# A change to a kernel

A Trainium2 kernel in Tile for eight cores. Each change is traced through the code before it is run; then its result is given, and at the end why.

## The inputs

From the reference program:

~~~python
kernel_name = 'mk_flamingo_gated_d1_seqx_r8_5dbd93'
~~~

The reference program's inputs, by name, type and shape, before any split over the cores:

~~~text
x: bfloat16 [8, 128, 256]
ctx_2048: bfloat16 [8, 128, 256]
g_xattn: bfloat16 [1]
g_ffn: bfloat16 [1]
L0_xattn_ssm_kernel: bfloat16 [16, 256]
L0_xattn_D: bfloat16 [16]
L0_ffn_w_norm: bfloat16 [256]
L0_ffn_w_router: bfloat16 [256, 32]
L0_ffn_w_gate: bfloat16 [32, 256, 176]
L0_ffn_w_up: bfloat16 [32, 256, 176]
L0_ffn_w_down: bfloat16 [32, 176, 256]
L0_ffn_sw_gate: bfloat16 [256, 704]
L0_ffn_sw_up: bfloat16 [256, 704]
L0_ffn_sw_down: bfloat16 [704, 256]
L0_ffn_w_shared_gate: bfloat16 [256, 1]
~~~

## The kernel

This version passes the check below.

~~~python
import numpy as np
import ml_dtypes
import concourse.bass as bass
from concourse import mybir
from concourse.libnrt import (
    PhysicalAddress,
    get_dma_mask_from_physical,
    logical_to_physical_core_id,
)
ACT = mybir.ActivationFunctionType
ALU = mybir.AluOpType
BF = mybir.dt.bfloat16
F32 = mybir.dt.float32
ALL8 = ("core_a", "core_b", "hbm")
NCORE = 8
P = 128
FR = mybir.dt.float32r
POOL = mybir.EngineType.Pool
SP = mybir.EngineType.SP
ACTE = mybir.EngineType.Activation
GROUP4 = ("core_b", "hbm")
def input_shard_spec():
    return {
        "x": (None, ALL8, None),
        "ctx_2048": (None, ALL8, None),
        "L0_xattn_ssm_kernel": (ALL8, None),
        "L0_xattn_D": (ALL8,),
        "L0_ffn_w_gate": (GROUP4, None, None),
        "L0_ffn_w_up": (GROUP4, None, None),
        "L0_ffn_w_down": (GROUP4, None, None),
    }
def _order_tables():
    b = np.arange(P) // 16
    r = np.arange(P) % 16
    before_b = b[:, None] < b[None, :]
    same_b = b[:, None] == b[None, :]
    before_r = r[:, None] < r[None, :]
    t = np.stack([before_b | (same_b & before_r), before_b | same_b, before_b], axis=1)
    return t.astype(np.float32).astype(ml_dtypes.bfloat16)
def kernel(tc, ins, outs):
    nc = tc.nc
    order_t = nc.inline_tensor(_order_tables(), name="order_tab")
    with (
        tc.sbuf_pool(name="sb", bufs=1) as sb,
        tc.psum_pool(name="ps", bufs=1) as ps,
        tc.tile_pool(name="dr", bufs=1, space=bass.MemoryType.DRAM) as dr,
    ):
        _body(tc, nc, ins, outs[0], sb, ps, order_t, dr)
def _arms(tc, engines):
    for arm in tc.SwitchCoreId(engines, n=128):
        chip = arm.logical - arm.logical % NCORE
        yield arm, arm.logical % NCORE, chip
def _to(arm, chip, rank):
    dst = logical_to_physical_core_id(chip + rank, arm.node_id_4)
    pa = PhysicalAddress.from_phys(dst)
    return pa, get_dma_mask_from_physical(arm.pa.phys, dst)
def _body(tc, nc, ins, out, sb, ps, order_t, dr):
    def S(shape, dt, name):
        return sb.tile(shape, dt, name=name)
    def bank(shape, dt=F32):
        return ps.tile(shape, dt, tag="bank", bufs=6, name="bank")
    def acc(shape, dt=F32):
        return ps.tile(shape, dt, tag="acc", bufs=2, name="acc")
    xin = S([P, 3, 2, P], BF, "xin")
    gm_all = S([P, NCORE, 64], BF, "gm_all")
    part_in = S([P, 3, 256], BF, "part_in")
    fin_dr = dr.tile([8, P, 256], BF, name="fin_dr")
    with tc.collective(
        replica_groups=[list(range(NCORE))],
        shared_outs=[xin[:], gm_all[:], part_in[:], fin_dr[:]],
        sems=6,
    ) as cc, tc.manual_schedule():
        _compute(tc, nc, ins, out, S, bank, acc, order_t, cc, xin, gm_all, part_in, fin_dr)
def _compute(tc, nc, ins, out, S, bank, acc, order_t, cc, xin, gm_all, part_in, fin_dr):
    s_x, s_g, s_f, s_f1, *s_p = cc.sems
    ksb = S([1, 2, P], BF, "ksb")
    d_sb = S([1, 2], BF, "d_sb")
    kpad = S([1, 256, 2], F32, "kpad")
    ctx_sb = S([P, 256], BF, "ctx_sb")
    x_sb = S([P, 256], BF, "x_sb")
    ta_bf = S([P, 2, P], BF, "ta_bf")
    ta = S([P, 2, P], FR, "ta")
    tb = S([P, P, 2], F32, "tb")
    ident = S([P, P], BF, "ident")
    ident32 = S([P, P], F32, "ident32")
    flip = S([P, P], BF, "flip")
    mhalf = S([P, 1], F32, "mhalf")
    warm = S([P, 512], BF, "warm")
    gts = S([P, 2], BF, "gts")
    tg = S([P, 2], F32, "tg")
    wn = S([P, 2], BF, "wn")
    wn32 = S([P, 2], F32, "wn32")
    wr = S([P, 2, 32], BF, "wr")
    wsg = S([P, 2, 1], BF, "wsg")
    rw = S([P, 2, 34], FR, "rw")
    order_sb = S([P, 3, P], BF, "order_sb")
    swg = S([P, 2, 704], BF, "swg")
    swu = S([P, 2, 704], BF, "swu")
    swd = S([P, 6, 256], BF, "swd")
    wg = S([P, 2, 8 * 176], BF, "wg")
    wu = S([P, 2, 8 * 176], BF, "wu")
    wd = S([P, 11, 256], BF, "wd")
    xT = S([P, 2, P], BF, "xT")
    xTr = S([P, 2, P], FR, "xTr")
    gm = S([P, 64], BF, "gm")
    part_out = S([P, 3, 256], BF, "part_out")
    fin = S([P, 256], BF, "fin")
    ksrc = ins["L0_xattn_ssm_kernel"]
    nc.sync.dma_start(out=ksb[:], in_=ksrc[:, 0:P].rearrange("(o h) l -> o h l", o=1))
    nc.scalar.dma_start(out=d_sb[:], in_=ins["L0_xattn_D"][:].rearrange("(o h) -> o h", o=1))
    nc.sync.dma_start(out=x_sb[:], in_=ins["x"][:, :, :].rearrange("b r l -> (b r) l"))
    nc.scalar.dma_start(out=ctx_sb[:], in_=ins["ctx_2048"][:, :, :].rearrange("b r l -> (b r) l"))
    wsrc = [
        (w[:].rearrange("p k (e f) -> p k e f", f=176)[:, k], ins[n][:, :, :].rearrange("e (p k) f -> p k e f", k=2)[:, k])
        for w, n in ((wg, "L0_ffn_w_gate"), (wu, "L0_ffn_w_up"))
        for k in range(2)
    ]
    k_ap = ksrc[:, :]
    nc.sync.dma_start(
        out=ta_bf[:], in_=bass.AP(k_ap.tensor, k_ap.offset + 1, [[1, P], [256, 2], [1, P]])
    )
    nc.sync.dma_start(out=wsrc[0][0][:, 0:4], in_=wsrc[0][1][:, 0:4])
    dum = S([1, 2], F32, "dum")
    nc.vector.memset(warm[:], 0.0)
    nc.vector.memset(dum[:], 0.0)
    nc.scalar.activation(dum[:, 0:1], dum[:, 1:2], ACT.Silu)
    nc.vector.memset(kpad[:, 0:P], 0.0)
    pid = nc.vector.partition_id()
    e0 = 8 * (pid % 4)
    w_at = []
    for d in range(4):
        reg = nc.vector.alloc_register(f"core{d}")
        if d:
            nc.vector.reg_alu(reg, pid, d, ALU.bitwise_xor)
        else:
            nc.vector.reg_mov(reg, pid)
        at = []
        for mul, add, top_val in ((8, 0, 56), (64, e0, 472)):
            r = nc.vector.alloc_register(f"at{d}_{mul}")
            nc.vector.reg_mul(r, reg, mul)
            if mul == 64:
                nc.vector.reg_add(r, r, add)
            at.append(nc.vector.snap(r, donate=True, min_val=0, max_val=top_val))
        w_at.append(at)
    nc.gpsimd.memset(ident32[:], 0.0)
    nc.gpsimd.affine_select(
        out=ident32[:], in_=ident32[:], compare_op=ALU.not_equal, fill=1.0, base=0,
        pattern=[[-1, P]], channel_multiplier=1,
    )
    nc.gpsimd.tensor_copy(ident[:], ident32[:])
    nc.gpsimd.memset(flip[:], 0.0)
    nc.gpsimd.affine_select(
        out=flip[:], in_=flip[:], compare_op=ALU.not_equal, fill=1.0, base=1 - P,
        pattern=[[1, P]], channel_multiplier=1,
    )
    nc.gpsimd.memset(mhalf[:], -0.5)
    def warm_up(n):
        wp = bank([P, 512])
        for _ in range(n):
            nc.tensor.matmul(wp[:], lhsT=warm[:, 0:P], rhs=warm[:], start=True, stop=True)
    def rsqrt(v, eps, nm):
        r = S([P, 1], F32, nm + "r")
        if eps is None:
            nc.gpsimd.tensor_tensor(r[:], v, mhalf[:], ALU.pow)
            return r
        t = S([P, 1], F32, nm + "t")
        nc.vector.tensor_scalar(t[:], v, eps, None, ALU.add)
        nc.gpsimd.tensor_tensor(r[:], t[:], mhalf[:], ALU.pow)
        return r
    nc.vector.tensor_copy(kpad[:, P:256].rearrange("o l h -> o h l"), ksb[:])
    nc.vector.tensor_add(kpad[:, P], ksb[:, :, 0], d_sb[:])
    p_ap = kpad[:]
    nc.sync.dma_start(
        out=tb[:].rearrange("m l h -> m (l h)"), in_=bass.AP(p_ap.tensor, p_ap.offset + 2 * P, [list(p_ap.ap[0]), [-2, P], [1, 2 * P]])
    )
    for i, n in enumerate(("g_xattn", "g_ffn")):
        nc.sync.dma_start(out=gts[:, i : i + 1], in_=ins[n][:].partition_broadcast(P))
    nc.sync.dma_start(out=wsrc[0][0][:, 4:8], in_=wsrc[0][1][:, 4:8])
    nc.sync.dma_start(out=wsrc[1][0], in_=wsrc[1][1])
    nc.sync.dma_start(out=wn[:], in_=ins["L0_ffn_w_norm"][:].rearrange("(p k) -> p k", k=2))
    nc.sync.dma_start(out=wr[:], in_=ins["L0_ffn_w_router"][:, :].rearrange("(p k) e -> p k e", k=2))
    nc.sync.dma_start(out=wsg[:], in_=ins["L0_ffn_w_shared_gate"][:, :].rearrange("(p k) e -> p k e", k=2))
    nc.sync.dma_start(out=wsrc[2][0], in_=wsrc[2][1])
    nc.sync.dma_start(out=wsrc[3][0], in_=wsrc[3][1])
    nc.sync.dma_start(out=order_sb[:], in_=order_t[:, :, :])
    mvq = S([P, 2], F32, "mvq")
    stq = S([P, 6], F32, "stq")
    nc.vector.bn_stats(stq[:], x_sb[:])
    nc.vector.bn_aggr(mvq[:], stq[:])
    rq = rsqrt(mvq[:, 1:2], 1e-5, "q")
    q_sb = S([P, 256], FR, "q_sb")
    nc.vector.tensor_scalar(q_sb[:], x_sb[:], mvq[:, 0:1], None, ALU.subtract)
    warm_up(7)
    kT = S([P, 2, P], BF, "kT")
    ktp = bank([P, 2, P], BF)
    for mc in range(2):
        nc.tensor.transpose(ktp[:, mc], ctx_sb[:, mc * P : (mc + 1) * P], ident[:])
    tap = bank([P, 2, P])
    nc.tensor.matmul(tap[:], lhsT=flip[:], rhs=ta_bf[:], start=True, stop=True)
    nc.vector.tensor_copy(kT[:], ktp[:])
    diagq = S([P, P], FR, "diagq")
    nc.scalar.activation(diagq[:], ident32[:], ACT.Copy, scale=rq[:])
    nc.scalar.copy(ta[:], tap[:])
    warm_up(3)
    kv = S([P, 2, 2, 512], FR, "kv")
    def products(eng, mc, h):
        kk = kT[:, mc].rearrange("p (b h i) -> p h b i", b=8, h=2)[:, h]
        eng.tensor_tensor(
            kv[:, mc, h].rearrange("p (b i j) -> p b i j", b=8, i=8),
            kk.unsqueeze(3).broadcast_to([P, 8, 8, 8]),
            kk.unsqueeze(2).broadcast_to([P, 8, 8, 8]),
            ALU.mult,
        )
    products(nc.vector, 0, 0)
    products(nc.gpsimd, 1, 0)
    products(nc.vector, 0, 1)
    products(nc.gpsimd, 1, 1)
    qtp = bank([P, 2, P])
    for lc in range(2):
        nc.tensor.matmul(qtp[:, lc], lhsT=q_sb[:, lc * P : (lc + 1) * P], rhs=diagq[:], start=True, stop=True)
    qT = S([P, 2, P], F32, "qT")
    nc.scalar.copy(qT[:], qtp[:])
    tbr = tb[:].bitcast(FR)
    z = S([P, 2, 8, P], FR, "z")
    identg = S([P, P], FR, "identg")
    xa = [acc([P, P]), acc([P, P])]
    cut = {(0, 0): (0, 8), (0, 1): (0, 4, 8), (1, 0): (0, 8), (1, 1): (0, 6, 8)}
    yps = {k: [bank([P, 8, j - i, 8]) for i, j in zip(c, c[1:])] for k, c in cut.items()}
    def conv(lc, h, mc):
        w = ta[:, h] if lc > mc else tbr[:, :, h]
        c = cut[lc, h]
        for y, i, j in reversed(list(zip(yps[lc, h], c, c[1:]))):
            rhs = kv[:, mc, h].rearrange("p (b ij) -> p b ij", b=8)[:, :, 8 * i : 8 * j]
            nc.tensor.matmul(y[:], lhsT=w, rhs=rhs, start=(mc == 0), stop=(mc == lc))
    def times_q(eng, lc, h, i0, i1):
        c = cut[lc, h]
        n = max(n for n in range(len(c) - 1) if c[n] <= i0)
        y = yps[lc, h][n][:, :, i0 - c[n] : i1 - c[n]]
        if eng is nc.gpsimd:
            y_sb = S([P, 8, i1 - i0, 8], F32, f"y{lc}{h}{i0}")
            nc.scalar.copy(y_sb[:], y)
            y = y_sb[:]
        eng.tensor_mul(
            z[:, lc].rearrange("p i (b h j) -> p h b i j", b=8, h=2)[:, h, :, i0:i1],
            y,
            qT[:, lc].rearrange("p (b h i) -> p h b i", b=8, h=2)[:, h, :, i0:i1]
            .unsqueeze(3).broadcast_to([P, 8, i1 - i0, 8]),
        )
    x1 = S([P, 2, P], F32, "x1")
    st1 = S([P, 2, 6], F32, "st1")
    mv1 = S([P, 2], F32, "mv1")
    def sum_i(lc, i0, i1):
        for i in range(i0, i1):
            nc.tensor.matmul(xa[lc][:], lhsT=z[:, lc, i], rhs=identg[:], start=False, stop=(i == 7))
    conv(0, 0, 0)
    conv(1, 0, 0)
    conv(0, 1, 0)
    conv(1, 0, 1)
    for lc in range(2):
        nc.tensor.matmul(
            xa[lc][:], lhsT=ident[:], rhs=x_sb[:, lc * P : (lc + 1) * P], start=True, stop=False
        )
    nc.scalar.activation(tg[:], gts[:], ACT.Tanh)
    nc.scalar.activation(identg[:], ident32[:], ACT.Copy, scale=tg[:, 0:1])
    times_q(nc.vector, 0, 0, 0, 4)
    times_q(nc.vector, 0, 1, 0, 4)
    times_q(nc.vector, 0, 0, 4, 8)
    times_q(nc.gpsimd, 0, 1, 4, 8)
    conv(1, 1, 0)
    conv(1, 1, 1)
    times_q(nc.gpsimd, 1, 1, 6, 8)
    sum_i(0, 0, 8)
    nc.gpsimd.tensor_copy(wn32[:], wn[:])
    nc.gpsimd.tensor_copy(rw[:, :, 0:32], wr[:])
    nc.gpsimd.tensor_copy(rw[:, :, 32:33], wsg[:])
    nc.gpsimd.tensor_copy(rw[:, :, 33:34], wsg[:])
    times_q(nc.vector, 1, 0, 0, 4)
    times_q(nc.vector, 1, 1, 0, 4)
    times_q(nc.vector, 1, 0, 4, 8)
    times_q(nc.vector, 1, 1, 4, 6)
    sum_i(1, 0, 8)
    nc.vector.bn_stats(st1[:, 0], xa[0][:])
    eps1 = 1e-11 / (1.0 + 1e-6)
    nc.vector.tensor_scalar(st1[:, 0, 2:3], st1[:, 0, 2:3], 256.0 * eps1, None, ALU.add)
    nc.scalar.copy(x1[:, 0], xa[0][:])
    nc.vector.bn_stats(st1[:, 1], xa[1][:])
    nc.vector.bn_aggr(mv1[:], st1[:])
    rs = rsqrt(mv1[:, 1:2], None, "s")
    x1f = x1[:].rearrange("p a l -> p (a l)")
    xc = S([P, 256], FR, "xc")
    diag = S([P, P], FR, "diag")
    for lc in range(2):
        nc.vector.tensor_scalar(xc[:, lc * P : (lc + 1) * P], xa[lc][:], mv1[:, 0:1], None, ALU.subtract)
    nc.scalar.copy(x1[:, 1], xa[1][:])
    nc.vector.tensor_scalar(diag[:], ident32[:], rs[:], (1.0 + 1e-6) ** -0.5, ALU.mult, ALU.mult)
    warm_up(6)
    for k in range(2):
        xnp = bank([P, P])
        nc.tensor.matmul(xnp[:], lhsT=xc[:, k::2], rhs=diag[:], start=True, stop=True)
        if k == 0:
            nc.scalar.activation(xT[:, k], xnp[:], ACT.Copy, scale=wn32[:, k : k + 1])
            xnp0 = xnp
        else:
            nc.vector.tensor_scalar(xT[:, k], xnp[:], wn32[:, k : k + 1], None, ALU.mult)
            nc.vector.tensor_scalar(xTr[:, 0], xnp0[:], wn32[:, 0:1], None, ALU.mult)
            nc.scalar.activation(xTr[:, k], xnp[:], ACT.Copy, scale=wn32[:, k : k + 1])
    for arm, me, chip in _arms(tc, [POOL]):
        for d in (1, 2, 3):
            pa, mask = _to(arm, chip, me ^ d)
            cc.remote_dma(
                xin[:, d - 1], xT[:], remote_sem=s_x, pid=pa.pnc, routing_id=pa.rid, dma_engine_mask=mask
            )
    cc.wait_inc(s_x, 48, acquire=[xin[:]])
    r1 = rsqrt(mv1[:, 1:2], 1e-5 - eps1, "r1")
    r1t = S([P, 1], F32, "r1t")
    nc.gpsimd.tensor_mul(r1t[:], r1[:], tg[:, 1:2])
    base = S([P, 256], F32, "base")
    nc.gpsimd.tensor_scalar(base[:], x1f, mv1[:, 0:1], r1t[:], ALU.subtract, ALU.mult)
    nc.gpsimd.tensor_add(base[:], base[:], x1f)
    h_own = S([P, 11, P], BF, "h_own")
    hs_own = S([P, 11, P], BF, "hs_own")
    hs = S([P, 11, 384], BF, "hs")
    h1 = S([P, 11, 384], BF, "h1")
    hw_own = S([P, 11, P], BF, "hw_own")
    hw = S([P, 11, 384], BF, "hw")
    wbc = S([P, 4, P], BF, "wbc")
    def own_mm(w, s0, s1):
        dst = bank([P, s1 - s0, P])
        for s in range(s0, s1):
            for k in range(2):
                nc.tensor.matmul(
                    dst[:, s - s0], lhsT=w[:, k, s::11], rhs=xT[:, k], start=(k == 0), stop=(k == 1)
                )
        return dst
    cuts = ((0, 4), (4, 8), (8, 11))
    own_g = [own_mm(wg, 0, 4)]
    lg = acc([P, 34])
    for k in range(2):
        nc.tensor.matmul(lg[:], lhsT=xTr[:, k], rhs=rw[:, k], start=(k == 0), stop=(k == 1))
    own_g += [own_mm(wg, *c) for c in cuts[1:]]
    own_u = [own_mm(wu, *c) for c in cuts]
    top = S([P, 8], F32, "top")
    nc.vector.max(top[:], lg[:, 0:32])
    nq = S([P, 1], F32, "nq")
    nc.vector.tensor_scalar(nq[:], top[:, 0:1], -0.25, None, ALU.mult)
    th = S([P, 32], F32, "th")
    nc.scalar.activation(th[:], lg[:, 0:32], ACT.Tanh, bias=nq[:], scale=0.25)
    ths = S([P, 1], F32, "ths")
    nc.scalar.activation(ths[:], lg[:, 32:33], ACT.Tanh, scale=0.5)
    nc.scalar.activation(hs_own[:, 0:4], own_g[0][:], ACT.Silu)
    nc.vector.tensor_scalar(gm[:, 32:64], lg[:, 0:32], top[:, 3:4], None, ALU.is_ge)
    den = S([P, 32], F32, "den")
    nc.vector.tensor_scalar(den[:], th[:], -1.0, 1.0, ALU.mult, ALU.add)
    nc.vector.reciprocal(den[:], den[:])
    rt = S([P, 32], F32, "rt")
    nc.vector.scalar_tensor_tensor(rt[:], th[:], 1.0, den[:], ALU.add, ALU.mult)
    ex = S([P, 32], F32, "ex")
    zs = S([P, 1], F32, "zs")
    nc.scalar.activation(ex[:], rt[:], ACT.Square, accum_out=zs[:])
    for (s0, s1), gp in zip(cuts[1:], own_g[1:]):
        nc.scalar.activation(hs_own[:, s0:s1], gp[:], ACT.Silu)
    nc.vector.tensor_mul(h_own[:, 0:4], own_u[0][:], hs_own[:, 0:4])
    rz = S([P, 1], F32, "rz")
    nc.vector.reciprocal(rz[:], zs[:])
    nc.vector.scalar_tensor_tensor(gm[:, 0:32], ex[:], rz[:], gm[:, 32:64], ALU.mult, ALU.mult)
    sg_tg = S([P, 1], F32, "sg_tg")
    i_g = cc.remote_dma_broadcast_einops(gm_all[:], gm[:], remote_sem=s_g, repeat="R p f -> S p R f")
    cc.wait_inc(s_g, i_g, acquire=[gm_all[:]])
    for (s0, s1), up in zip(cuts[1:], own_u[1:]):
        nc.vector.tensor_mul(h_own[:, s0:s1], up[:], hs_own[:, s0:s1])
    def gate_up(s, between=None):
        gp = bank([P, 3, P])
        for k in range(2):
            nc.tensor.matmul(gp[:], lhsT=wg[:, k, s::11], rhs=xin[:, :, k], start=(k == 0), stop=(k == 1))
        if between:
            between()
        up = bank([P, 3, P])
        for k in range(2):
            nc.tensor.matmul(up[:], lhsT=wu[:, k, s::11], rhs=xin[:, :, k], start=(k == 0), stop=(k == 1))
        nc.scalar.activation(hs[:, s], gp[:].rearrange("p a t -> p (a t)"), ACT.Silu)
        return up
    def times_up(s, up):
        nc.vector.tensor_mul(h1[:, s], up[:].rearrange("p a t -> p (a t)"), hs[:, s])
    def weigh(s, eng):
        eng.tensor_mul(hw[:, s], h1[:, s], wbc[:, 1:4].rearrange("p a t -> p (a t)"))
    for s in range(2):
        times_up(s, gate_up(s))
    mine = S([P, 8, 8], BF, "mine")
    nc.vector.tensor_copy(mine[:], gm_all[:, :, 32:64][:, :, bass.ds(e0, 8)])
    nc.gpsimd.memset(swd[0:64, 5, :], 0.0)
    nc.gpsimd.tensor_scalar(sg_tg[:], ths[:], 0.5, 0.5, ALU.mult, ALU.add)
    nc.gpsimd.tensor_mul(sg_tg[:], sg_tg[:], tg[:, 1:2])
    nc.gpsimd.tensor_copy(swg[0:1, 0, 0:1], mine[0:1, 0, 0:1])
    nc.sync.dma_start(out=swg[:], in_=ins["L0_ffn_sw_gate"][:, :].rearrange("(p k) f -> p k f", k=2))
    nc.sync.dma_start(out=swu[:], in_=ins["L0_ffn_sw_up"][:, :].rearrange("(p k) f -> p k f", k=2))
    nc.sync.dma_start(
        out=wd[:],
        in_=ins["L0_ffn_w_down"][:, :, :].rearrange("e f c -> (e f) c").rearrange("(n s) c -> n s c", s=11),
    )
    sd = ins["L0_ffn_sw_down"]
    nc.sync.dma_start(out=swd[:, 0:5, :], in_=sd[0:640, :].rearrange("(s p) c -> p s c", p=P))
    nc.sync.dma_start(out=swd[64:128, 5, :], in_=sd[640:704, :])
    times_up(2, gate_up(2))
    pos = acc([P, 8, 8])
    def positions():
        mms = [(0, slice(0, 8), None)]
        mms += [(1, slice(c + 1, 8), c) for c in range(7)]
        mms += [(2, slice(0, c), c) for c in range(1, 8)]
        for n, (t, cols, c) in enumerate(mms):
            rhs = mine[:] if c is None else mine[:, c : c + 1].broadcast_to([P, cols.stop - cols.start, 8])
            nc.tensor.matmul(
                pos[:, cols], lhsT=order_sb[:, t], rhs=rhs, start=(n == 0), stop=(n == len(mms) - 1)
            )
    up3 = gate_up(3, positions)
    w_exp = S([P, 4, 8, 16], BF, "w_exp")
    gmf = gm_all[:].rearrange("p c e -> p (c e)")
    posf = pos[:].rearrange("p c e -> p (c e)")
    for d, (p_at, g_at) in enumerate(w_at):
        nc.vector.scalar_tensor_tensor(
            w_exp[:, d],
            posf[:, bass.ds(p_at, 8)].unsqueeze(2).broadcast_to([P, 8, 16]),
            128.0,
            gmf[:, bass.ds(g_at, 8)].unsqueeze(2).broadcast_to([P, 8, 16]),
            ALU.is_lt,
            ALU.mult,
        )
    times_up(3, up3)
    up4 = gate_up(4)
    wbp = acc([P, 4, P])
    for d in range(4):
        nc.tensor.matmul(
            wbp[:, d], lhsT=w_exp[:, d].rearrange("p e f -> p (e f)"), rhs=ident[:], start=True, stop=True
        )
    nc.scalar.copy(wbc[:], wbp[:])
    times_up(4, up4)
    weigh(0, nc.vector)
    for s in range(1, 5):
        weigh(s, nc.gpsimd)
    for s in range(5, 11):
        times_up(s, gate_up(s))
        for i in {6: (5,), 7: (6,), 8: (7,), 9: (9,), 10: (10,)}.get(s, ()):
            weigh(i, nc.vector)
        if s == 8:
            weigh(8, nc.gpsimd)
    sh = S([P, 6, P], BF, "sh")
    shg = S([P, 6, P], BF, "shg")
    def shared(c0, c1):
        gp = bank([P, c1 - c0, P])
        up = bank([P, c1 - c0, P])
        for w, dst in ((swg, gp), (swu, up)):
            for c in range(c0, c1):
                f0 = min(128 * c, 576)
                for k in range(2):
                    nc.tensor.matmul(
                        dst[:, c - c0], lhsT=w[:, k, f0 : f0 + P], rhs=xT[:, k], start=(k == 0), stop=(k == 1)
                    )
        nc.scalar.activation(shg[:, c0:c1], gp[:], ACT.Silu)
        nc.vector.tensor_mul(sh[:, c0:c1], up[:], shg[:, c0:c1])
    for d in (1, 2, 3):
        ap = acc([P, 256])
        for n, s in enumerate((0, 1, 2, 5, 6, 3, 7, 4, 9, 8, 10)):
            nc.tensor.matmul(
                ap[:], lhsT=hw[:, s, (d - 1) * P : d * P], rhs=wd[:, s], start=(n == 0), stop=(n == 10)
            )
        nc.scalar.activation(part_out[:, d - 1], ap[:], ACT.Copy, scale=tg[:, 1:2])
        for arm, me, chip in _arms(tc, [POOL]):
            pa, mask = _to(arm, chip, me ^ d)
            cc.remote_dma(
                part_in[:, d - 1], part_out[:, d - 1], remote_sem=s_p[d // 3],
                pid=pa.pnc, routing_id=pa.rid, dma_engine_mask=mask,
            )
    cc.wait_inc(s_p[0], 32, acquire=[part_in[:, 0:2]])
    cc.wait_inc(s_p[1], 16, acquire=[part_in[:, 2]])
    nc.vector.tensor_mul(hw_own[:], h_own[:], wbc[:, 0:1].broadcast_to([P, 11, P]))
    shared(0, 4)
    shared(4, 6)
    acco = acc([P, 256])
    for s in range(11):
        nc.tensor.matmul(acco[:], lhsT=hw_own[:, s], rhs=wd[:, s], start=(s == 0), stop=(s == 10))
    for d in range(3):
        nc.gpsimd.tensor_add(base[:], base[:], part_in[:, d])
    for j in range(2):
        cols = slice(j * P, j * P + P)
        nc.vector.scalar_tensor_tensor(base[:, cols], acco[:, cols], tg[:, 1:2], base[:, cols], ALU.mult, ALU.add)
    shp = [bank([P, P]), bank([P, P])]
    for j, sp in enumerate(shp):
        cols = slice(j * P, j * P + P)
        for c in range(6):
            nc.tensor.matmul(sp[:], lhsT=sh[:, c], rhs=swd[:, c, cols], start=(c == 0), stop=(c == 5))
        nc.vector.scalar_tensor_tensor(fin[:, cols], sp[:], sg_tg[:], base[:, cols], ALU.mult, ALU.add)
    for arm, me, chip in _arms(tc, [POOL, SP, ACTE]):
        if me != 0:
            pa, mask = _to(arm, chip, 0)
            cc.remote_dma(
                fin_dr[:, 16 * me : 16 * me + 16, :], fin[:], remote_sem=(s_f, s_f1)[me // 4],
                pid=pa.pnc, routing_id=pa.rid, dma_engine_mask=mask,
            )
            continue
        nc.sync.dma_start(out=out[:, 0:16, :], in_=fin[:])
        for ranks, sem, eng in ((range(4, 8), s_f1, nc.sync), (range(1, 4), s_f, nc.scalar)):
            n = sum(
                get_dma_mask_from_physical(
                    logical_to_physical_core_id(chip + r, arm.node_id_4), arm.pa.phys
                ).bit_count()
                for r in ranks
            )
            rows = slice(16 * ranks[0], 16 * ranks[-1] + 16)
            cc.wait_inc(sem, n, acquire=[fin_dr[:, rows]])
            eng.dma_start(out=out[:, rows, :], in_=fin_dr[:, rows])
~~~

## The check

Each version is built for the chip and then run in the instruction-level simulator with its race detector on. The run must end, and the outputs must be finite and agree with the reference within bounds. A version can fail by a data race, a semaphore race, a deadlock, NaN or inf, wrong values, a read of memory that it has not written, or a refusal by the build. The simulator fills memory that was never written with NaN and refuses most reads of bytes that still belong to an earlier tile. Tile gives a tile its slot at its first write; tiles of one tag take their slots in the order in which the code first writes them, while other ready work may be reordered; a deadlock over slots is found when the kernel is built.

## Change 1, to the kernel above

~~~diff
--- before.py
+++ after.py
@@ -90,18 +90,16 @@
     tg = S([P, 2], F32, "tg")
     wn = S([P, 2], BF, "wn")
     wn32 = S([P, 2], F32, "wn32")
-    wr = S([P, 2, 32], BF, "wr")
-    wsg = S([P, 2, 1], BF, "wsg")
-    rw = S([P, 2, 34], FR, "rw")
+    rw = S([P, 2, 33], BF, "rw")
     order_sb = S([P, 3, P], BF, "order_sb")
     swg = S([P, 2, 704], BF, "swg")
     swu = S([P, 2, 704], BF, "swu")
     swd = S([P, 6, 256], BF, "swd")
-    wg = S([P, 2, 8 * 176], BF, "wg")
-    wu = S([P, 2, 8 * 176], BF, "wu")
+    wg = S([P, 8, 2, 176], BF, "wg")
+    wu = S([P, 8, 2, 176], BF, "wu")
     wd = S([P, 11, 256], BF, "wd")
     xT = S([P, 2, P], BF, "xT")
-    xTr = S([P, 2, P], FR, "xTr")
+    xlo = S([P, 2, P], BF, "xlo")
     gm = S([P, 64], BF, "gm")
     part_out = S([P, 3, 256], BF, "part_out")
     fin = S([P, 256], BF, "fin")
@@ -110,16 +108,16 @@
     nc.scalar.dma_start(out=d_sb[:], in_=ins["L0_xattn_D"][:].rearrange("(o h) -> o h", o=1))
     nc.sync.dma_start(out=x_sb[:], in_=ins["x"][:, :, :].rearrange("b r l -> (b r) l"))
     nc.scalar.dma_start(out=ctx_sb[:], in_=ins["ctx_2048"][:, :, :].rearrange("b r l -> (b r) l"))
-    wsrc = [
-        (w[:].rearrange("p k (e f) -> p k e f", f=176)[:, k], ins[n][:, :, :].rearrange("e (p k) f -> p k e f", k=2)[:, k])
-        for w, n in ((wg, "L0_ffn_w_gate"), (wu, "L0_ffn_w_up"))
-        for k in range(2)
-    ]
+    def load_experts(w, n, e_0, e_1):
+        nc.sync.dma_start(
+            out=w[:, e_0:e_1].rearrange("p e k f -> p e (k f)"),
+            in_=ins[n][e_0:e_1, :, :].rearrange("e (p k) f -> p e (k f)", k=2),
+        )
     k_ap = ksrc[:, :]
     nc.sync.dma_start(
         out=ta_bf[:], in_=bass.AP(k_ap.tensor, k_ap.offset + 1, [[1, P], [256, 2], [1, P]])
     )
-    nc.sync.dma_start(out=wsrc[0][0][:, 0:4], in_=wsrc[0][1][:, 0:4])
+    load_experts(wg, "L0_ffn_w_gate", 0, 4)
     dum = S([1, 2], F32, "dum")
     nc.vector.memset(warm[:], 0.0)
     nc.vector.memset(dum[:], 0.0)
@@ -175,13 +173,12 @@
     )
     for i, n in enumerate(("g_xattn", "g_ffn")):
         nc.sync.dma_start(out=gts[:, i : i + 1], in_=ins[n][:].partition_broadcast(P))
-    nc.sync.dma_start(out=wsrc[0][0][:, 4:8], in_=wsrc[0][1][:, 4:8])
-    nc.sync.dma_start(out=wsrc[1][0], in_=wsrc[1][1])
+    load_experts(wg, "L0_ffn_w_gate", 4, 8)
     nc.sync.dma_start(out=wn[:], in_=ins["L0_ffn_w_norm"][:].rearrange("(p k) -> p k", k=2))
-    nc.sync.dma_start(out=wr[:], in_=ins["L0_ffn_w_router"][:, :].rearrange("(p k) e -> p k e", k=2))
-    nc.sync.dma_start(out=wsg[:], in_=ins["L0_ffn_w_shared_gate"][:, :].rearrange("(p k) e -> p k e", k=2))
-    nc.sync.dma_start(out=wsrc[2][0], in_=wsrc[2][1])
-    nc.sync.dma_start(out=wsrc[3][0], in_=wsrc[3][1])
+    nc.sync.dma_start(out=rw[:, :, 0:32], in_=ins["L0_ffn_w_router"][:, :].rearrange("(p k) e -> p k e", k=2))
+    nc.sync.dma_start(out=rw[:, :, 32:33], in_=ins["L0_ffn_w_shared_gate"][:, :].rearrange("(p k) e -> p k e", k=2))
+    load_experts(wu, "L0_ffn_w_up", 0, 4)
+    load_experts(wu, "L0_ffn_w_up", 4, 8)
     nc.sync.dma_start(out=order_sb[:], in_=order_t[:, :, :])
     mvq = S([P, 2], F32, "mvq")
     stq = S([P, 6], F32, "stq")
@@ -271,9 +268,6 @@
     times_q(nc.gpsimd, 1, 1, 6, 8)
     sum_i(0, 0, 8)
     nc.gpsimd.tensor_copy(wn32[:], wn[:])
-    nc.gpsimd.tensor_copy(rw[:, :, 0:32], wr[:])
-    nc.gpsimd.tensor_copy(rw[:, :, 32:33], wsg[:])
-    nc.gpsimd.tensor_copy(rw[:, :, 33:34], wsg[:])
     times_q(nc.vector, 1, 0, 0, 4)
     times_q(nc.vector, 1, 1, 0, 4)
     times_q(nc.vector, 1, 0, 4, 8)
@@ -294,16 +288,15 @@
     nc.scalar.copy(x1[:, 1], xa[1][:])
     nc.vector.tensor_scalar(diag[:], ident32[:], rs[:], (1.0 + 1e-6) ** -0.5, ALU.mult, ALU.mult)
     warm_up(6)
+    xnp = [bank([P, P]), bank([P, P])]
     for k in range(2):
-        xnp = bank([P, P])
-        nc.tensor.matmul(xnp[:], lhsT=xc[:, k::2], rhs=diag[:], start=True, stop=True)
-        if k == 0:
-            nc.scalar.activation(xT[:, k], xnp[:], ACT.Copy, scale=wn32[:, k : k + 1])
-            xnp0 = xnp
-        else:
-            nc.vector.tensor_scalar(xT[:, k], xnp[:], wn32[:, k : k + 1], None, ALU.mult)
-            nc.vector.tensor_scalar(xTr[:, 0], xnp0[:], wn32[:, 0:1], None, ALU.mult)
-            nc.scalar.activation(xTr[:, k], xnp[:], ACT.Copy, scale=wn32[:, k : k + 1])
+        nc.tensor.matmul(xnp[k][:], lhsT=xc[:, k::2], rhs=diag[:], start=True, stop=True)
+    nc.scalar.activation(xT[:, 0], xnp[0][:], ACT.Copy, scale=wn32[:, 0:1])
+    nc.vector.tensor_scalar(xT[:, 1], xnp[1][:], wn32[:, 1:2], None, ALU.mult)
+    for k in range(2):
+        nc.vector.scalar_tensor_tensor(
+            xlo[:, k], xnp[k][:], wn32[:, k : k + 1], xT[:, k], ALU.mult, ALU.subtract
+        )
     for arm, me, chip in _arms(tc, [POOL]):
         for d in (1, 2, 3):
             pa, mask = _to(arm, chip, me ^ d)
@@ -324,21 +317,29 @@
     hw_own = S([P, 11, P], BF, "hw_own")
     hw = S([P, 11, 384], BF, "hw")
     wbc = S([P, 4, P], BF, "wbc")
-    def own_mm(w, s0, s1):
-        dst = bank([P, s1 - s0, P])
+    def own_mm(w, dst, s0, s1):
         for s in range(s0, s1):
             for k in range(2):
                 nc.tensor.matmul(
-                    dst[:, s - s0], lhsT=w[:, k, s::11], rhs=xT[:, k], start=(k == 0), stop=(k == 1)
+                    dst[:, s % 4], lhsT=w[:, :, k, s::11], rhs=xT[:, k], start=(k == 0), stop=(k == 1)
                 )
-        return dst
     cuts = ((0, 4), (4, 8), (8, 11))
-    own_g = [own_mm(wg, 0, 4)]
-    lg = acc([P, 34])
-    for k in range(2):
-        nc.tensor.matmul(lg[:], lhsT=xTr[:, k], rhs=rw[:, k], start=(k == 0), stop=(k == 1))
-    own_g += [own_mm(wg, *c) for c in cuts[1:]]
-    own_u = [own_mm(wu, *c) for c in cuts]
+    own_g = [bank([P, c[1] - c[0], P]) for c in cuts]
+    own_u = [bank([P, c[1] - c[0], P]) for c in cuts]
+    lg = acc([P, 33])
+    def router(x, first):
+        for k in range(2):
+            nc.tensor.matmul(
+                lg[:], lhsT=x[:, k], rhs=rw[:, k], start=(first and k == 0), stop=(not first and k == 1)
+            )
+    own_mm(wg, own_g[0], 0, 4)
+    router(xT, True)
+    own_mm(wg, own_g[1], 4, 6)
+    router(xlo, False)
+    own_mm(wg, own_g[1], 6, 8)
+    own_mm(wg, own_g[2], 8, 11)
+    for dst, c in zip(own_u, cuts):
+        own_mm(wu, dst, *c)
     top = S([P, 8], F32, "top")
     nc.vector.max(top[:], lg[:, 0:32])
     nq = S([P, 1], F32, "nq")
@@ -371,12 +372,12 @@
     def gate_up(s, between=None):
         gp = bank([P, 3, P])
         for k in range(2):
-            nc.tensor.matmul(gp[:], lhsT=wg[:, k, s::11], rhs=xin[:, :, k], start=(k == 0), stop=(k == 1))
+            nc.tensor.matmul(gp[:], lhsT=wg[:, :, k, s::11], rhs=xin[:, :, k], start=(k == 0), stop=(k == 1))
         if between:
             between()
         up = bank([P, 3, P])
         for k in range(2):
-            nc.tensor.matmul(up[:], lhsT=wu[:, k, s::11], rhs=xin[:, :, k], start=(k == 0), stop=(k == 1))
+            nc.tensor.matmul(up[:], lhsT=wu[:, :, k, s::11], rhs=xin[:, :, k], start=(k == 0), stop=(k == 1))
         nc.scalar.activation(hs[:, s], gp[:].rearrange("p a t -> p (a t)"), ACT.Silu)
         return up
     def times_up(s, up):
@@ -438,10 +439,10 @@
         weigh(s, nc.gpsimd)
     for s in range(5, 11):
         times_up(s, gate_up(s))
-        for i in {6: (5,), 7: (6,), 8: (7,), 9: (9,), 10: (10,)}.get(s, ()):
+        for i in {6: (5,), 7: (6,), 8: (7,), 9: (8,), 10: (10,)}.get(s, ()):
             weigh(i, nc.vector)
-        if s == 8:
-            weigh(8, nc.gpsimd)
+        if s == 9:
+            weigh(9, nc.gpsimd)
     sh = S([P, 6, P], BF, "sh")
     shg = S([P, 6, P], BF, "shg")
     def shared(c0, c1):
@@ -458,7 +459,7 @@
         nc.vector.tensor_mul(sh[:, c0:c1], up[:], shg[:, c0:c1])
     for d in (1, 2, 3):
         ap = acc([P, 256])
-        for n, s in enumerate((0, 1, 2, 5, 6, 3, 7, 4, 9, 8, 10)):
+        for n, s in enumerate((0, 1, 2, 5, 6, 3, 7, 4, 8, 9, 10)):
             nc.tensor.matmul(
                 ap[:], lhsT=hw[:, s, (d - 1) * P : d * P], rhs=wd[:, s], start=(n == 0), stop=(n == 10)
             )
@@ -474,20 +475,21 @@
     nc.vector.tensor_mul(hw_own[:], h_own[:], wbc[:, 0:1].broadcast_to([P, 11, P]))
     shared(0, 4)
     shared(4, 6)
-    acco = acc([P, 256])
-    for s in range(11):
-        nc.tensor.matmul(acco[:], lhsT=hw_own[:, s], rhs=wd[:, s], start=(s == 0), stop=(s == 10))
-    for d in range(3):
-        nc.gpsimd.tensor_add(base[:], base[:], part_in[:, d])
+    nc.gpsimd.tensor_add(base[:], base[:], part_in[:, 0])
+    nc.gpsimd.tensor_add(base[:], base[:], part_in[:, 1])
+    nc.vector.tensor_add(base[:], base[:], part_in[:, 2])
     for j in range(2):
         cols = slice(j * P, j * P + P)
-        nc.vector.scalar_tensor_tensor(base[:, cols], acco[:, cols], tg[:, 1:2], base[:, cols], ALU.mult, ALU.add)
-    shp = [bank([P, P]), bank([P, P])]
-    for j, sp in enumerate(shp):
+        acco = acc([P, P])
+        for s in range(11):
+            nc.tensor.matmul(acco[:], lhsT=hw_own[:, s], rhs=wd[:, s, cols], start=(s == 0), stop=(s == 10))
+        nc.vector.scalar_tensor_tensor(base[:, cols], acco[:], tg[:, 1:2], base[:, cols], ALU.mult, ALU.add)
+    for j in range(2):
         cols = slice(j * P, j * P + P)
+        shp = bank([P, P])
         for c in range(6):
-            nc.tensor.matmul(sp[:], lhsT=sh[:, c], rhs=swd[:, c, cols], start=(c == 0), stop=(c == 5))
-        nc.vector.scalar_tensor_tensor(fin[:, cols], sp[:], sg_tg[:], base[:, cols], ALU.mult, ALU.add)
+            nc.tensor.matmul(shp[:], lhsT=sh[:, c], rhs=swd[:, c, cols], start=(c == 0), stop=(c == 5))
+        nc.vector.scalar_tensor_tensor(fin[:, cols], shp[:], sg_tg[:], base[:, cols], ALU.mult, ALU.add)
     for arm, me, chip in _arms(tc, [POOL, SP, ACTE]):
         if me != 0:
             pa, mask = _to(arm, chip, 0)
~~~

### Trace

1. Hunks, in order.
- Tiles: `wr`, `wsg` and `xTr` go. `rw` becomes `[P, 2, 33]` BF, `wg`/`wu` become `[P, 8, 2, 176]`, and `xlo` is new.
- Weight loads: `load_experts` replaces `wsrc`. `rw` is filled by two DMAs, and three gpsimd copies go.
- xT: two `bank` tiles in a list. `xlo` is made by two `scalar_tensor_tensor`.
- Own matmuls and router: `own_mm` takes `dst` and writes `dst[:, s % 4]`. `lg` is `[P, 33]`, accumulated over four matmuls.
- `gate_up`: new `lhsT` index.
- Columns 8 and 9 of `weigh` swap engines, and the order of the `ap` sum changes.
- Tail: one of the `base` additions moves to Vector. `acco` becomes two `[P, P]` tiles, and `shp` is allocated in the loop.

2. Weight layout. The destination `w[:, e_0:e_1].rearrange("p e k f -> p e (k f)")` has k step 176 and f step 1, so (k f) is one run of 352. The source `"e (p k) f -> p e (k f)"` has k step 176 and f step 1, p step 352, e step 256*176. The shapes are [128, 4, 352] on both sides. Calls (0,4) and (4,8) are made for both names, so all 8 experts are filled. The dtype is bf16 on both sides, so the sync queue carries no cast.

3. Do the new stationary columns mean the same hidden units? Old: `w[:, k, s::11]` over 1408 columns, column n at s + 11n. New: `w[:, :, k, s::11]` gives [P, 8, 16], column (e, j) being unit 176e + s + 11j. With n = 16e + j, 11n = 176e + 11j. For s=0, n=17: old 187; new e=1, j=1 gives 176+11 = 187. For s=10, j=15: 10+165 = 175, the last legal index. M is 8*16 = 128, which matches `dst[:, s % 4]` with 128 partitions. `wd`, with "(n s) c", keeps its meaning.

4. Is a stationary operand with two free dims legal? The Trainium skill's SBUF page describes an operand as one start address with step/count pairs in a 4-D pattern, later dims being element steps. Here the steps are 352 and 11, small against the 16-bit field, and dim 0 steps a row. Fast weight load takes chunks of 32 columns, here two experts, 704 elements apart, a step below 1,024; the column step 11 is in range too. The skill does not say how a two-level column pattern is split into chunks. No printed rule refuses it; some risk stays with the build.

5. `rw`. The router DMA fills `rw[:, :, 0:32]` and the gate DMA fills `rw[:, :, 32:33]`: disjoint columns that together cover all 33. Both DMAs are traced before `router`. The width of 34 belonged to the float32r form; with bf16, 33 moving columns begin at byte 0 or 66, multiples of 2. Readers use `lg[:, 0:32]` and `lg[:, 32:33]`; column 33 is read nowhere.

6. xT and `xlo`. `xnp[0]` and `xnp[1]` are written by PE. ACT reads `xnp[0]` into `xT[:, 0]`; Vector reads `xnp[1]` into `xT[:, 1]`, another bank. Then `xlo[:, 0]` = xnp[0]*wn32 − xT[:, 0]. Could Vector and ACT meet in bank xnp[0]? The Vector op reads `xT[:, 0]`, which the ACT op writes, so it follows ACT's completion. Operands: one PSUM tensor, one SBUF pointer scalar, one SBUF tensor. That keeps to the limit of one PSUM input. `wn32` is still produced by the kept `nc.gpsimd.tensor_copy(wn32[:], wn[:])`.

7. Router accumulation by hand. `router(xT, True)`: k=0 start True, stop False; k=1 start False, stop False. `router(xlo, False)`: k=0 start False, stop False; k=1 stop True. Between them `own_mm(wg, own_g[1], 4, 6)` issues start matmuls. Does that clear `lg`'s bits? The PSUM page limits the clear to the bank holding the output; `own_g[1]` is a `bank` tile and `lg` an `acc` tile, both padded to a whole bank. `lg` stays intact.

8. `own_g[1]` is filled in two calls: s=4,5 to slices 0,1, then s=6,7 to slices 2,3. The start at s=6 clears bits but not data, and slices 0,1 are already complete with no further addition. For 8..10 the slices are 0,1,2 in a tile of 3. Nothing is lost.

9. Router accuracy. The high part plus bf16 residual leaves about 2^-17 to 2^-18 relative error per element, and the values in `rw` are bf16 exactly as before. Could the `is_ge` on `top[:, 3:4]` flip? The maximum and the compare read the same `lg`, so exactly the top four are kept barring ties. Against the reference, a near-tie would be needed in the core's 128 tokens (1024 over all cores). It is unlikely, though the printed lines cannot exclude it.

10. Slots. First writes on `bank`: warm, xnp0, xnp1, g0, g1, g2, u0, u1, u2. With 6 slots, u0 needs the warm tile, u1 needs xnp0 and u2 needs xnp1. The last readers of xnp are the `xlo` ops, early in Vector's queue, waiting only on work already issued. Then gate_up(0) needs g0, released by the Silu, and g1, released by a later Silu. The first Silu follows `th` and the later one also `ex`; `th` and `ex` need Vector ops on `lg`; the `lg` sum ends before g1 is full. No PE instruction they need sits behind the blocked gate_up, so no cycle forms.

11. `acc`: xa0, xa1, lg, pos, wbp, three `ap`, acco0, acco1. acco0 and acco1 take slots of earlier `ap` tiles, freed by ACT. acco0 is read in full by its `scalar_tensor_tensor`, and shp0/shp1 use `bank`. PE order acco0, acco1, shp0, shp1 waits on nothing later.

12. `weigh` coverage: 0 Vector; 1–4 gpsimd; 5,6,7,8 on Vector at s=6,7,8,9; 9 on gpsimd at s=9 after `times_up(9)`; 10 at s=10. All eleven come after their `h1`. The `ap` order lists 0..10 once each, so the start at n=0 and stop at n=10 are right.

13. Vector now reads `part_in[:, 2]`. What orders it after the arrival? `cc.wait_inc(s_p[1], 16, acquire=[part_in[:, 2]])` names those bytes; the same form already carries `xin` to PE and `gm_all` to Vector. `base` passes gpsimd, gpsimd, Vector, then the j ops, tracked as tile dependencies. Can the Vector wait stall a peer? Its `part_out` sends depend on `ap` and `part_out`, whose Vector work precedes this op. Senders and counts 32 and 16 are unchanged, so no semaphore changes meaning.

14. Space falls: `wr`, `wsg` and `xTr` leave, `rw` shrinks, and `xlo` adds 512 bytes.

15. Weighing. No ordering, slot or index fault was found. The riskiest new access is the stationary pattern `w[:, :, k, s::11]`; its value is closed by 16e + j = n and its form by the 4-D operand layout. A small chance remains of a build refusal there, and a smaller one of a top-four flip. The forecast is a pass.

Verdict before the run: it passes the check (chance of passing: 84 in 100).

### Result

The version was refused by the build.

~~~text
AssertionError: matmul: the stationary operand (lhsT) lowers to [[2816, 128], [352, 8], [11, 16]], which must be a [K, M] pattern with exactly one free dimension (got 3 dims including the partition dim); slice or rearrange lhsT so its free dims merge (the compiler back end: "RHS AP can only have one free dimension")
~~~

## Trying a fix

The message refuses a stationary operand of [[2816, 128], [352, 8], [11, 16]] and asks for exactly one free dimension. Change 1 sets it off with `wg = S([P, 8, 2, 176], BF, "wg")`, and likewise `wu`. A row is 8*2*176 = 2816 elements, and `w[:, :, k, s::11]` steps 352 between experts and 11 within one. The two dims merge only if the expert step is 16*11 = 176, but the other k block of 176 lies between. `own_mm` and both matmuls of `gate_up` share the slip. A repair can make the experts of one k adjacent, as in `[P, 2, 8 * 176]`, and `load_experts` then has to write that layout. Cutting M per expert instead would start outputs at partition 16, off the 32-partition column tiles.

~~~diff
--- before.py
+++ after.py
@@ -96,6 +96,6 @@
     swu = S([P, 2, 704], BF, "swu")
     swd = S([P, 6, 256], BF, "swd")
-    wg = S([P, 8, 2, 176], BF, "wg")
-    wu = S([P, 8, 2, 176], BF, "wu")
+    wg = S([P, 2, 8 * 176], BF, "wg")
+    wu = S([P, 2, 8 * 176], BF, "wu")
     wd = S([P, 11, 256], BF, "wd")
     xT = S([P, 2, P], BF, "xT")
@@ -110,8 +110,9 @@
     nc.scalar.dma_start(out=ctx_sb[:], in_=ins["ctx_2048"][:, :, :].rearrange("b r l -> (b r) l"))
     def load_experts(w, n, e_0, e_1):
-        nc.sync.dma_start(
-            out=w[:, e_0:e_1].rearrange("p e k f -> p e (k f)"),
-            in_=ins[n][e_0:e_1, :, :].rearrange("e (p k) f -> p e (k f)", k=2),
-        )
+        for k in range(2):
+            nc.sync.dma_start(
+                out=w[:].rearrange("p k (e f) -> p k e f", f=176)[:, k, e_0:e_1],
+                in_=ins[n][:, :, :].rearrange("e (p k) f -> p k e f", k=2)[:, k, e_0:e_1],
+            )
     k_ap = ksrc[:, :]
     nc.sync.dma_start(
@@ -322,5 +323,5 @@
             for k in range(2):
                 nc.tensor.matmul(
-                    dst[:, s % 4], lhsT=w[:, :, k, s::11], rhs=xT[:, k], start=(k == 0), stop=(k == 1)
+                    dst[:, s % 4], lhsT=w[:, k, s::11], rhs=xT[:, k], start=(k == 0), stop=(k == 1)
                 )
     cuts = ((0, 4), (4, 8), (8, 11))
@@ -373,10 +374,10 @@
         gp = bank([P, 3, P])
         for k in range(2):
-            nc.tensor.matmul(gp[:], lhsT=wg[:, :, k, s::11], rhs=xin[:, :, k], start=(k == 0), stop=(k == 1))
+            nc.tensor.matmul(gp[:], lhsT=wg[:, k, s::11], rhs=xin[:, :, k], start=(k == 0), stop=(k == 1))
         if between:
             between()
         up = bank([P, 3, P])
         for k in range(2):
-            nc.tensor.matmul(up[:], lhsT=wu[:, :, k, s::11], rhs=xin[:, :, k], start=(k == 0), stop=(k == 1))
+            nc.tensor.matmul(up[:], lhsT=wu[:, k, s::11], rhs=xin[:, :, k], start=(k == 0), stop=(k == 1))
         nc.scalar.activation(hs[:, s], gp[:].rearrange("p a t -> p (a t)"), ACT.Silu)
         return up
~~~

The stationary pattern becomes one free dimension of 128 columns at step 11, the form the passing kernel used, and unit s + 11n is unchanged. Each load call now issues two DMAs, one per k, eight in all, which together fill all 2816 columns of each tensor; the space total stays the same. The remaining risk lies in what the refusal hid: the split router sum, the slots of the early `bank` tiles, and the reordered tail. Each of them traces clean. Chance of passing: 88 in 100.

The patched version passed the check.

The run confirms that the message is gone and the rest of change 1 passes with the patch, which was not run on a chip. The patch cures the fault for the check and adds no order. It gives up the expert-major layout and its joined runs of 352 elements: each load call is two DMAs with runs of 176. The split router sum and reordered tail were not tested alone.

## Why change 1 failed

The deciding rule comes from the build's message: a matmul's stationary operand must have exactly one free dimension. Before the change k was outermost in `wg` and `wu`. The experts of one k were then adjacent, so `w[:, k, s::11]` was one run of 128 columns at a single step, across expert borders too.

On a chip. The build refuses this version, so no program exists and nothing reaches a chip.

The trace in hindsight. Step 4 asked the right question and closed it wrongly: it cited "an operand as one start address with step/count pairs in a 4-D pattern". That is the general encoding of an operand; it was taken as leave for a stationary operand in particular.

The step also called the "column step 11" in range. Column 15 of expert 0 is at 165 and column 16 at 352, a jump of 187, so no single column step exists. The fast-weight-load text in the Trainium skill's page "TensorE: Matmul & The Clock Gate" derives the distance between chunks as 32·step, which would be 352, while the step itself found 704. That mismatch was a sign that the text describes a pattern with one column step. The step also held the 704 against 1,024, but that bound is on the column step, not on the distance between chunks.

The numbers were at hand: 16 columns at step 11 span 176, and step 4 gives an expert step of 352. Step 3 looked at values only, and no step asked whether the dims merge. Step 15 did name this access as the riskiest, but it repeated the false ground of step 4 by calling its form closed "by the 4-D operand layout". The run of the patched version showed no second fault.

To carry over. When a weight tile's layout changes under a matmul, lower each `lhsT` slice to step/count pairs and check that the free dims merge into one (outer step = inner count × inner step). A slice that picks the right elements can still be refused as a stationary operand.
